# A change to a kernel

A Trainium2 kernel in Tile for eight cores. Each change is traced through the code before it is run; then its result is given, and at the end why.

## The inputs

From the reference program:

~~~python
kernel_name = 'mk_conv_preact_d2_conv_nchw128_3c73a5'
~~~

The reference program's inputs, by name, type and shape, before any split over the cores:

~~~text
x: bfloat16 [8, 128, 256, 256]
L0_conv_theta_s: bfloat16 [128, 2]
L0_conv_w_dw: bfloat16 [128]
L0_conv_w_pw: bfloat16 [128, 128]
L1_conv_w_c1: bfloat16 [128, 512]
L1_conv_b_c1: bfloat16 [128]
L1_conv_bn1_g: bfloat16 [128]
L1_conv_bn1_b: bfloat16 [128]
L1_conv_dw_w: bfloat16 [128, 1, 3, 3]
L1_conv_dw_b: bfloat16 [128]
L1_conv_gn_g: bfloat16 [128]
L1_conv_gn_b: bfloat16 [128]
L1_conv_pw1_w: bfloat16 [128, 128]
L1_conv_pw1_b: bfloat16 [128]
L1_conv_pw2_w: bfloat16 [128, 128]
L1_conv_pw2_b: bfloat16 [128]
L1_conv_w_c2: bfloat16 [512, 128]
L1_conv_b_c2: bfloat16 [512]
L1_conv_bn2_g: bfloat16 [512]
L1_conv_bn2_b: bfloat16 [512]
~~~

## The kernel

This version passes the check below. Parts that the changes do not touch are left out, as marked.

~~~python
import numpy as np
import concourse.bass as bass
from concourse import mybir
from concourse.libnrt import (
    PhysicalAddress,
    get_dma_mask_from_physical,
    logical_to_physical_core_id,
)
f32 = mybir.dt.float32
bf = mybir.dt.bfloat16
A = mybir.ActivationFunctionType
ALU = mybir.AluOpType
ET = mybir.EngineType
PSUM = bass.MemoryType.PSUM
GROUPS = [list(range(8))]
NBLK = 32
def input_shard_spec():
    return {"x": (("core_a", "core_b", "hbm"), None, None, None)}
def _consts():
    c = np.arange(128)
    sel = np.zeros((128, 4, 128), np.float32)
    for g in range(4):
        for m in range(128):
            sel[32 * g + m % 32, g, m] = 1.0
    e32 = (c[:, None] % 32 == np.arange(32)[None, :]).astype(np.float32)
    g4 = (c[:, None] // 4 == c[None, :] // 4).astype(np.float32) / 4.0
    return sel.reshape(128, 512), e32, g4, np.eye(128, dtype=np.float32)
def kernel(tc, ins, outs):
    nc = tc.nc
    V, S, T, PL = nc.vector, nc.scalar, nc.tensor, nc.gpsimd
    out = outs[0]
    xin = ins["x"][:, :, :, :].rearrange("n c h w -> (n c) h w")
    sel_np, e32_np, g4_np, id_np = _consts()
    def cload(tile, arr, name):
        t = nc.inline_tensor(np.ascontiguousarray(arr, dtype=np.float32), name=name)
        nc.gpsimd.dma_start(tile, t[:, :])
    with tc.tile_pool(name="const", bufs=1) as cp, tc.tile_pool(name="big", bufs=1) as bp:
        B = bp.tile([128, NBLK, 2048], bf, name="B")
        ident = cp.tile([128, 128], bf, name="ident")
        ph = cp.tile([128, 128], bf, name="ph")
        mh = cp.tile([128, 128], bf, name="mh")
        g4 = cp.tile([128, 128], f32, name="g4")
        ones = cp.tile([128, 128], f32, name="ones")
        pw2T = cp.tile([128, 128], bf, name="pw2T")
        c2f = cp.tile([128, 4, 128], f32, name="c2f")
        c2b = cp.tile([128, 4, 128], bf, name="c2b")
        wc2 = cp.tile([128, 4, 128], bf, name="wc2")
        Wg1 = cp.tile([128, 4, 128], bf, name="Wg1")
        Wp = cp.tile([128, 4, 128], f32, name="Wp")
        W1s = cp.tile([128, 4, 128], bf, name="W1s")
        D2 = cp.tile([128, 9, 32], bf, name="D2")
        vec = cp.tile([128, 96], f32, name="vec")
        vused = [0]
        def nv(n=1):
            a = vused[0]
            vused[0] += n
            assert vused[0] <= 96
            return vec[:, a : a + n]
        def rstd_of(var, eps):
            r = nv()
            V.tensor_scalar(r, var, eps, None, op0=ALU.add)
            PL.tensor_tensor(r, r, mhalf[:, 0:1], op=ALU.pow)
            return r
        mhalf = nv(4)
        V.memset(mhalf, -0.5)
        dbq = nv(4)
# ... lines 67 to 70 left out
        with tc.tile_pool(name="early", bufs=1) as ep, tc.tile_pool(name="stream", bufs=3) as sp, tc.tile_pool(
            name="psA", bufs=2, space=PSUM
        ) as pp:
            def psbig():
                return pp.tile([128, 4, 512], f32, name="pbig", tag="pbig")
            sel = ep.tile([128, 4, 128], f32, name="sel")
            selb = ep.tile([128, 4, 128], bf, name="selb")
            e32 = ep.tile([128, 32], bf, name="e32")
            D = ep.tile([128, 9, 32], bf, name="D")
            W0wd = ep.tile([128, 128], f32, name="W0wd")
            W0s = ep.tile([128, 128], bf, name="W0s")
            Wq = ep.tile([128, 4, 128], bf, name="Wq")
            stx = ep.tile([128, 128, 6], f32, name="stx")
            raw = ep.tile([128, 128 * 8], bf, name="raw")
            svec = ep.tile([128, 64], bf, name="svec")
            sv = ep.tile([128, 64], f32, name="sv")
            chunks = []
            def load_chunk(k):
                xc = sp.tile([128, 34, 256], bf, name="xc", tag="xc")
                r0 = 32 * k - 1
                lo, hi = max(r0, 0), min(r0 + 34, 256)
                mid = lo + 16
                nc.sync.dma_start(xc[:, lo - r0 : mid - r0, :], xin[:, lo:mid, :])
                nc.sync.dma_start(xc[:, mid - r0 : hi - r0, :], xin[:, mid:hi, :])
                if lo > r0:
                    PL.memset(xc[:, 0:1, :], 0.0)
                if hi < r0 + 34:
                    PL.memset(xc[:, 33:34, :], 0.0)
                return xc
            th = svec[:, 0:2]
            nc.sync.dma_start(th, ins["L0_conv_theta_s"][:, :])
            cload(e32[:], e32_np, "ce32")
            chunks.append(load_chunk(0))
            chunks.append(load_chunk(1))
            def vload(col, name, n=1):
                src = ins[name]
                if n == 1:
                    nc.scalar.dma_start(svec[:, col : col + 1], src[:].rearrange("(c u) -> c u", u=1))
                else:
                    nc.scalar.dma_start(svec[:, col : col + n], src[:].rearrange("(b c) -> c b", c=128))
# ... lines 111 to 145 left out
            V.tensor_copy(sv[:, 2:ncol], svec[:, 2:ncol])
            def vv(nm):
                c0, n = vc[nm]
                return sv[:, c0 : c0 + n]
            wyx = ep.tile([128, 2, 3], f32, name="wyx")
            tmp6 = ep.tile([128, 2, 3], f32, name="tmp6")
# ... lines 152 to 157 left out
            tap = ep.tile([128, 9], f32, name="tap")
            for ky in range(3):
                V.tensor_scalar(tap[:, 3 * ky : 3 * ky + 3], wyx[:, 1, :], wyx[:, 0, ky : ky + 1], None, op0=ALU.mult)
            for t9 in range(9):
                V.tensor_scalar(D[:, t9, :], e32[:], tap[:, t9 : t9 + 1], None, op0=ALU.mult)
            def dw_taps():
                order = [4, 0, 1, 2, 3, 5, 6, 7, 8]
                return [(t9, t9 // 3, t9 % 3 - 1) for t9 in order]
            for k in range(8):
                xc = chunks[k]
                for j in range(4):
                    b = 4 * k + j
                    ps = psbig()
                    pv = ps[:].rearrange("p g (r c) -> p g r c", c=64)
                    for n9, (t9, dy, dx) in enumerate(dw_taps()):
                        for g in range(4):
                            for q in range(4):
                                lo = 64 * q + dx
                                c0, c1 = max(lo, 0), min(lo + 64, 256)
                                T.matmul(
                                    pv[32 * q : 32 * q + 32, g, :, c0 - lo : c1 - lo],
                                    D[32 * g : 32 * g + 32, t9, :],
                                    xc[32 * g : 32 * g + 32, 8 * j + dy : 8 * j + dy + 8, c0:c1],
                                    start=(n9 == 0),
                                    stop=(n9 == 8),
# ... lines 183 to 189 left out
                    S.activation(B[:, b, :], ps[:].rearrange("p a b -> p (a b)"), A.Identity)
                if k + 2 < 8:
                    chunks.append(load_chunk(k + 2))
                if k == 1:
                    pt = psbig()
                    T.matmul(pt[:, 0, 0:128], rw(0), ident[:], start=True, stop=True)
                    for i in range(4):
                        T.matmul(pt[:, 1, 128 * i : 128 * i + 128], rw(1 + i), ident[:], start=True, stop=True)
                    T.matmul(pt[:, 0, 128:256], rw(5), ident[:], start=True, stop=True)
                    T.matmul(pt[:, 0, 256:384], rw(6), ident[:], start=True, stop=True)
                    for i in range(4):
                        T.matmul(pt[:, 2, 128 * i : 128 * i + 128], wc2[:, i, :], ident[:], start=True, stop=True)
                    V.tensor_scalar(W0wd[:], pt[:, 0, 0:128], vv("L0_conv_w_dw"), None, op0=ALU.mult)
                    V.tensor_copy(pw2T[:], pt[:, 0, 256:384])
                    V.tensor_copy(c2f[:].rearrange("p a b -> p (a b)"), pt[:, 2, :])
                    V.tensor_copy(c2b[:].rearrange("p a b -> p (a b)"), pt[:, 2, :])
                    band = ep.tile([128, 4, 128], f32, name="band")
                    V.tensor_copy(band[:].rearrange("p a b -> p (a b)"), pt[:, 1, :])
                    hs = ep.tile([128, 4, 128], f32, name="hs")
                    for i, (u, w, o) in enumerate(
# ... lines 210 to 217 left out
                    pw1T = ep.tile([128, 128], f32, name="pw1T")
                    V.tensor_copy(pw1T[:], pt[:, 0, 128:256])
                    w1r = ep.tile([128, 128], bf, name="w1r")
                    V.tensor_scalar(w1r[:], pw1T[:], vv("L1_conv_gn_g"), None, op0=ALU.mult)
                    w1rf = ep.tile([128, 128], f32, name="w1rf")
                    V.tensor_copy(w1rf[:], w1r[:])
                    rhs2 = ep.tile([128, 2], f32, name="rhs2")
                    V.tensor_copy(rhs2[:, 0:1], vv("L1_conv_dw_b"))
                    V.memset(rhs2[:, 1:2], 1.0)
                    p2 = psbig()
                    for g in range(4):
                        T.matmul(p2[:, 0, 128 * g : 128 * g + 128], selb[:, g, :], w1r[:], start=True, stop=True)
                    T.matmul(p2[:, 1, 0:2], w1rf[:], rhs2[:], start=True, stop=True)
                    T.matmul(p2[:, 1, 2:3], pw1T[:], vv("L1_conv_gn_b"), start=True, stop=True)
                    for g in range(4):
                        T.matmul(p2[:, 2, g : g + 1], sel[:, g, :], vv("L1_conv_dw_b"), start=True, stop=True)
                    V.tensor_copy(Wg1[:].rearrange("p a b -> p (a b)"), p2[:, 0, :])
                    V.tensor_copy(A12, p2[:, 1, 0:2])
                    V.tensor_scalar(A3, p2[:, 1, 2:3], vv("L1_conv_pw1_b"), None, op0=ALU.add)
                    V.tensor_copy(dbq, p2[:, 2, 0:4])
                    V.tensor_copy(bn1g, vv("L1_conv_bn1_g"))
                    V.tensor_copy(bn1b, vv("L1_conv_bn1_b"))
                    V.tensor_copy(bn2g, vv("L1_conv_bn2_g"))
                    V.tensor_copy(bn2b, vv("L1_conv_bn2_b"))
                    for t9 in range(9):
                        V.tensor_scalar(D2[:, t9, :], e32[:], sv[:, dwc + t9 : dwc + t9 + 1], None, op0=ALU.mult)
            def group_stats(mean, var, eps):
                me = nv(2)
                V.tensor_copy(me[:, 0:1], mean)
                V.scalar_tensor_tensor(me[:, 1:2], mean, mean, var, op0=ALU.mult, op1=ALU.add)
                pg = psbig()
                T.matmul(pg[:, 0, 0:2], g4[:], me, start=True, stop=True)
                gm = nv(3)
                V.tensor_copy(gm[:, 0:2], pg[:, 0, 0:2])
                V.scalar_tensor_tensor(gm[:, 2:3], gm[:, 0:1], gm[:, 0:1], gm[:, 1:2], op0=ALU.mult, op1=ALU.subtract)
                V.tensor_scalar(gm[:, 2:3], gm[:, 2:3], -1.0, 0.0, op0=ALU.mult, op1=ALU.max)
                return gm[:, 0:1], rstd_of(gm[:, 2:3], eps)
            def hilo(mean):
                hl = ep.tile([128, 2], bf, name="hl")
                V.tensor_copy(hl[:, 0:1], mean)
                V.tensor_tensor(hl[:, 1:2], mean, hl[:, 0:1], op=ALU.subtract)
                return hl
            mv = nv(2)
            V.bn_aggr(mv, stx[:].rearrange("p a b -> p (a b)"))
            mu1, r1 = group_stats(mv[:, 0:1], mv[:, 1:2], 1e-5)
            V.tensor_scalar(W0s[:], W0wd[:], r1, None, op0=ALU.mult)
            pw = psbig()
            for g in range(4):
                T.matmul(pw[:, 0, 128 * g : 128 * g + 128], selb[:, g, :], W0s[:], start=True, stop=True)
            V.tensor_copy(Wq[:].rearrange("p a b -> p (a b)"), pw[:, 0, :])
            hl1 = hilo(mu1)
# ... lines 269 to 273 left out
            ed = ep.tile([128, 8], f32, name="ed")
# ... lines 275 to 277 left out
            for i, (ky, kx) in enumerate([(0, 0), (0, 2), (2, 0), (2, 2)]):
                V.tensor_scalar(ed[:, 4 + i : 5 + i], tap[:, 3 * ky + kx : 3 * ky + kx + 1], mt, -1.0, op0=ALU.mult, op1=ALU.mult)
            for g in range(4):
                T.matmul(pw[:, 2, 8 * g : 8 * g + 8], sel[:, g, :], ed[:], start=True, stop=True)
            edq = ep.tile([128, 4, 8], f32, name="edq")
            V.tensor_copy(edq[:].rearrange("p a b -> p (a b)"), pw[:, 2, 0:32])
            Bv = B[:].rearrange("p n (g r c) -> p n g r c", g=4, c=64)
            def patch(view, e, shape):
                sc = e
                while len(sc.shape) < len(shape):
                    sc = sc.unsqueeze(len(sc.shape))
                PL.tensor_tensor(view, view, sc.broadcast_to(shape), op=ALU.add)
            patch(Bv[:, 0, :, 0, :], edq[:, :, 0], [128, 4, 64])
            for g in range(4):
                PL.tensor_scalar(Bv[0:32, :, g, :, 0], Bv[0:32, :, g, :, 0], edq[0:32, g, 2:3], None, op0=ALU.add)
                PL.tensor_scalar(Bv[96:128, :, g, :, 63], Bv[96:128, :, g, :, 63], edq[96:128, g, 3:4], None, op0=ALU.add)
            PL.tensor_tensor(Bv[0:32, 0, :, 0, 0], Bv[0:32, 0, :, 0, 0], edq[0:32, :, 4], op=ALU.add)
            PL.tensor_tensor(Bv[96:128, 0, :, 0, 63], Bv[96:128, 0, :, 0, 63], edq[96:128, :, 5], op=ALU.add)
            patch(Bv[:, 31, :, 7, :], edq[:, :, 1], [128, 4, 64])
            PL.tensor_tensor(Bv[0:32, 31, :, 7, 0], Bv[0:32, 31, :, 7, 0], edq[0:32, :, 6], op=ALU.add)
            PL.tensor_tensor(Bv[96:128, 31, :, 7, 63], Bv[96:128, 31, :, 7, 63], edq[96:128, :, 7], op=ALU.add)
            for k in range(8):
                xr = sp.tile([128, 34, 256], bf, name="xc", tag="xc")
                for j in range(4):
                    nc.sync.dma_start(xr[:, 8 * j : 8 * j + 8, :], xin[:, 32 * k + 8 * j : 32 * k + 8 * j + 8, :])
                for j in range(4):
                    b = 4 * k + j
                    ps = psbig()
                    for g in range(4):
                        for q in range(4):
                            T.matmul(
                                ps[:, q, :],
# ... lines 310 to 315 left out
                    for q in range(4):
                        T.matmul(
                            ps[:, q, :],
                            ident[:],
                            xr[:, 8 * j : 8 * j + 8, 64 * q : 64 * q + 64],
                            start=False,
                            stop=True,
                        )
                    for q in range(4):
                        V.bn_stats(stx[:, 4 * b + q, :], ps[:, q, :])
                    S.activation(
                        B[:, b, :].rearrange("p (r q c) -> p q r c", q=4, c=64),
                        ps[:].rearrange("p q (r c) -> p q r c", c=64),
                        A.Identity,
                        bias=bias0,
                    )
            mv2 = nv(2)
            V.bn_aggr(mv2, stx[:].rearrange("p a b -> p (a b)"))
            V.tensor_tensor(mv2[:, 0:1], mv2[:, 0:1], bias0, op=ALU.add)
            mu2, r2 = group_stats(mv2[:, 0:1], mv2[:, 1:2], 1e-5)
            V.tensor_scalar(W1s[:], Wp[:], r2, None, op0=ALU.mult)
            hl2 = hilo(mu2)
            pk = psbig()
            for p in range(4):
                T.matmul(pk[:, 0, 0:2], W1s[:, p, :], hl2[:], start=(p == 0), stop=(p == 3))
            kneg = nv()
            V.tensor_reduce(kneg, pk[:, 0, 0:2], axis=mybir.AxisListType.X, op=ALU.add)
        with tc.tile_pool(name="late", bufs=1) as lp:
            G = lp.tile([128, 8, 2048], bf, name="G")
            sth = lp.tile([128, 32, 6], f32, name="sth")
            every1 = lp.tile([128, 8, 2], f32, name="every1")
            mine1 = lp.tile([128, 2], f32, name="mine1")
            every2 = lp.tile([128, 8, 8], f32, name="every2")
            mine2 = lp.tile([128, 8], f32, name="mine2")
            with tc.tile_pool(name="hp", bufs=1) as hp:
                H = hp.tile([128, 130, 130], bf, name="H")
# ... lines 352 to 354 left out
                PL.memset(H[:, :, 129:130], 0.0)
                def hint(k):
                    return H[:, 1 + 16 * k : 17 + 16 * k, 1:129]
                with tc.tile_pool(name="psB", bufs=2, space=PSUM) as pp:
                    def psbig():
                        return pp.tile([128, 4, 512], f32, name="pbig2", tag="pbig2")
                    for k in range(8):
                        ps = psbig()
                        for j in range(4):
                            blk = B[:, 4 * k + j, :].rearrange("p (r a w d) -> p a d r w", a=2, d=2, w=128)
                            for p in range(4):
                                T.matmul(
                                    ps[:, j, :],
# ... lines 368 to 372 left out
                            V.bn_stats(sth[:, 4 * k + j, :], ps[:, j, :])
                        S.activation(hint(k), ps[:].rearrange("p j (r w) -> p (j r) w", w=128), A.Identity)
# ... lines 375 to 400 left out
                    for k in range(8):
                        ps = psbig()
                        for n9, t9 in enumerate([4, 0, 1, 2, 3, 5, 6, 7, 8]):
                            dy, dx = t9 // 3, t9 % 3
                            for g in range(4):
                                for q in range(4):
                                    T.matmul(
                                        ps[32 * q : 32 * q + 32, g, :],
# ... lines 409 to 414 left out
                        for g in range(4):
                            V.bn_stats(sto[:, g, k, :], ps[:, g, :])
                        S.activation(G[:, k, :], ps[:].rearrange("p a b -> p (a b)"), A.Identity)
# ... lines 418 to 425 left out
                    m2 = nv(2)
                    V.tensor_reduce(m2, mm.rearrange("p (a b) -> p a b", a=2), axis=mybir.AxisListType.X, op=ALU.add)
                    pl = psbig()
                    T.matmul(pl[:, 0, 0:2], ones[:], m2, start=True, stop=True)
                    lm = nv(3)
                    V.tensor_copy(lm[:, 0:2], pl[:, 0, 0:2])
# ... lines 432 to 438 left out
                with tc.tile_pool(name="psC", bufs=1, space=PSUM) as pc, tc.tile_pool(name="ttp", bufs=1) as ttp:
                    TT = [ttp.tile([128, 4, 130], bf, name=f"TT{i}") for i in range(2)]
                    for t_ in TT:
                        V.memset(t_[:, :, 128:129], 1.0)
                    gram = pc.tile([128, 512], f32, name="gram")
                    nt = 0
                    for k in range(8):
                        ps = pc.tile([128, 4, 512], f32, name="pw", tag="pw")
                        for g in range(4):
                            for q in range(4):
                                T.matmul(
                                    ps[:, q, :],
# ... lines 451 to 456 left out
                        S.activation(
                            G[:, k, :].rearrange("p (r q c) -> p q r c", q=4, c=32),
                            ps[:].rearrange("p q (r c) -> p q r c", c=32),
                            A.Gelu,
                            scale=rl,
                            bias=bl,
                        )
                        for m in range(4):
                            pt = pc.tile([128, 4, 128], f32, name="pt", tag="pt", bufs=3)
                            for i in range(4):
                                rr = 4 * m + i
                                T.matmul(pt[:, i, :], G[:, k, 128 * rr : 128 * rr + 128], pw2T[:], start=True, stop=False)
                                T.matmul(pt[:, i, :], H[:, 1 + 16 * k + rr, 1:129], ident[:], start=False, stop=True)
                            tt = TT[nt % 2]
                            V.tensor_copy(tt[:, :, 0:128], pt[:])
                            for i in range(4):
                                T.matmul(
                                    gram[:, 0:129],
                                    tt[:, i, 0:128],
                                    tt[:, i, 0:129],
                                    start=(nt == 0 and i == 0),
                                    stop=(nt == 31 and i == 3),
                                )
                            nt += 1
                    gsb = ttp.tile([128, 129], f32, name="gsb")
                    V.tensor_scalar(gsb[:], gram[:, 0:129], 1.0 / 16384.0, None, op0=ALU.mult)
                    pb = pc.tile([128, 4, 512], f32, name="pw", tag="pw")
                    for i in range(4):
                        T.matmul(pb[:, i, 0:129], c2f[:, i, :], gsb[:], start=True, stop=True)
                    for i in range(4):
                        V.scalar_tensor_tensor(
                            g4[:],
                            pb[:, i, 0:128],
# ... lines 490 to 495 left out
                    V.tensor_copy(mine2[:, 0:4], pb[:, :, 128])
# ... lines 497 to 501 left out
                    for k in range(8):
                        pz = pc.tile([128, 4, 512], f32, name="pw", tag="pw")
                        for j in range(4):
                            T.matmul(pz[:, j, :], pw2T[:], G[:, k, 512 * j : 512 * j + 512], start=True, stop=False)
                            T.matmul(
                                pz[:, j, :],
                                ident[:],
                                H[:, 1 + 16 * k + 4 * j : 5 + 16 * k + 4 * j, 1:129],
                                start=False,
                                stop=True,
                            )
                        if k % 2:
                            V.tensor_copy(G[:, k, :], pz[:].rearrange("p a b -> p (a b)"))
                        else:
                            S.activation(G[:, k, :], pz[:].rearrange("p a b -> p (a b)"), A.Identity)
# ... lines 517 to 528 left out
            with tc.tile_pool(name="fin", bufs=1) as fp, tc.tile_pool(name="psD", bufs=1, space=PSUM) as pd:
                ring = fp.tile([128, 7, 2048], bf, name="ring")
                U = [fp.tile([128, 512], bf, name=f"U{i}") for i in range(4)]
                SG = {(0, 0): "++++", (0, 1): "++--", (1, 0): "+-+-", (1, 1): "+--+"}
                for b in range(NBLK):
                    rhs = G[:, b // 4, 512 * (b % 4) : 512 * (b % 4) + 512]
                    for i in range(4):
                        pz = pd.tile([128, 512], f32, name=f"pc{i}", tag=f"pc{i}")
# ... lines 537 to 539 left out
                    for a in range(2):
                        po = pd.tile([128, 2, 512], f32, name=f"po{a}", tag=f"po{a}")
# ... lines 542 to 548 left out
                with tc.collective(replica_groups=GROUPS, shared_outs=[ring[:]], sems=9) as cc:
                    for arm in tc.SwitchCoreId([ET.Pool, ET.SP], n=256):
                        par = arm.node_id_4 & 1
                        me = arm.logical % 8
                        base = arm.logical % 128 - me
                        def phys(r):
                            return logical_to_physical_core_id(base + r, par, trn_type="TRN2")
                        if me == 0:
# ... lines 557 to 576 left out
                        else:
                            pa = PhysicalAddress.from_phys(phys(0))
                            m = get_dma_mask_from_physical(phys(me), phys(0))
                            for b in range(NBLK):
                                if b:
                                    cc.wait_inc(cc.sems[8], 1, block_collective=True)
                                cc.remote_dma(
                                    ring[:, me - 1, :],
# ... lines 585 to 591 left out
~~~

## The check

Each version is built for the chip and then run in the instruction-level simulator with its race detector on. The run must end, and the outputs must be finite and agree with the reference within bounds. A version can fail by a data race, a semaphore race, a deadlock, NaN or inf, wrong values, a read of memory that it has not written, or a refusal by the build. The simulator fills memory that was never written with NaN and refuses most reads of bytes that still belong to an earlier tile. Tile gives a tile its slot at its first write; tiles of one tag take their slots in the order in which the code first writes them, while other ready work may be reordered; a deadlock over slots is found when the kernel is built. The race detector takes semaphore waits and drains, with what follows from them, as order. Queue order serves between TensorE's matmuls and transposes, except in the row-tile case below; on another engine it does not order a compute instruction's write after an earlier compute instruction's read, whatever the distance. It also counts as data races, when nothing orders them, two engines on one PSUM bank and 32-partition quadrant, reads included; two matmuls from different row tiles of one tiling mode into one bank and quadrant; and two Pool instructions in which different Q7 cores both read or both write the same 16 partitions, the cores being counted from each operand's start partition. A wait on an engine's compute instruction covers its earlier compute instructions. Most reads of SBUF or PSUM bytes last written under another tensor's name are refused, padding included.

## Change 1, to the kernel above

~~~diff
--- before.py
+++ after.py
@@ -46,7 +46,6 @@
         c2b = cp.tile([128, 4, 128], bf, name="c2b")
         wc2 = cp.tile([128, 4, 128], bf, name="wc2")
         Wg1 = cp.tile([128, 4, 128], bf, name="Wg1")
-        Wp = cp.tile([128, 4, 128], f32, name="Wp")
         W1s = cp.tile([128, 4, 128], bf, name="W1s")
         D2 = cp.tile([128, 9, 32], bf, name="D2")
         vec = cp.tile([128, 96], f32, name="vec")
@@ -71,13 +70,17 @@
         with tc.tile_pool(name="early", bufs=1) as ep, tc.tile_pool(name="stream", bufs=3) as sp, tc.tile_pool(
             name="psA", bufs=2, space=PSUM
         ) as pp:
-            def psbig():
-                return pp.tile([128, 4, 512], f32, name="pbig", tag="pbig")
+            def pspair():
+                return pp.tile([128, 2, 512], f32, name="ppair", tag="ppair", bufs=4)
+            def two():
+                a, b = pspair(), pspair()
+                return (a, b), (lambda i: (a, b)[i // 2][:, i % 2, :])
             sel = ep.tile([128, 4, 128], f32, name="sel")
             selb = ep.tile([128, 4, 128], bf, name="selb")
             e32 = ep.tile([128, 32], bf, name="e32")
             D = ep.tile([128, 9, 32], bf, name="D")
             W0wd = ep.tile([128, 128], f32, name="W0wd")
+            Wp = ep.tile([128, 4, 128], f32, name="Wp")
             W0s = ep.tile([128, 128], bf, name="W0s")
             Wq = ep.tile([128, 4, 128], bf, name="Wq")
             stx = ep.tile([128, 128, 6], f32, name="stx")
@@ -100,6 +103,8 @@
             th = svec[:, 0:2]
             nc.sync.dma_start(th, ins["L0_conv_theta_s"][:, :])
             cload(e32[:], e32_np, "ce32")
+            OH = ep.tile([8, 8, 64], bf, name="OH")
+            cload(OH[:].rearrange("p a b -> p (a b)"), np.repeat(np.eye(8), 64, axis=1), "coh")
             chunks.append(load_chunk(0))
             chunks.append(load_chunk(1))
             def vload(col, name, n=1):
@@ -167,15 +172,14 @@
                 xc = chunks[k]
                 for j in range(4):
                     b = 4 * k + j
-                    ps = psbig()
-                    pv = ps[:].rearrange("p g (r c) -> p g r c", c=64)
+                    pss, pq = two()
                     for n9, (t9, dy, dx) in enumerate(dw_taps()):
                         for g in range(4):
                             for q in range(4):
                                 lo = 64 * q + dx
                                 c0, c1 = max(lo, 0), min(lo + 64, 256)
                                 T.matmul(
-                                    pv[32 * q : 32 * q + 32, g, :, c0 - lo : c1 - lo],
+                                    pq(g)[32 * q : 32 * q + 32].rearrange("p (r c) -> p r c", c=64)[:, :, c0 - lo : c1 - lo],
                                     D[32 * g : 32 * g + 32, t9, :],
                                     xc[32 * g : 32 * g + 32, 8 * j + dy : 8 * j + dy + 8, c0:c1],
                                     start=(n9 == 0),
@@ -187,22 +191,25 @@
                             stx[:, 4 * b + r, :],
                             xc[:, 1 + 8 * j + 2 * r : 3 + 8 * j + 2 * r, :].rearrange("p a b -> p (a b)"),
                         )
-                    S.activation(B[:, b, :], ps[:].rearrange("p a b -> p (a b)"), A.Identity)
+                    for h in range(2):
+                        S.activation(
+                            B[:, b, 1024 * h : 1024 * h + 1024], pss[h][:].rearrange("p a b -> p (a b)"), A.Identity
+                        )
                 if k + 2 < 8:
                     chunks.append(load_chunk(k + 2))
                 if k == 1:
-                    pt = psbig()
+                    pt, pt2 = pspair(), pspair()
                     T.matmul(pt[:, 0, 0:128], rw(0), ident[:], start=True, stop=True)
                     for i in range(4):
                         T.matmul(pt[:, 1, 128 * i : 128 * i + 128], rw(1 + i), ident[:], start=True, stop=True)
                     T.matmul(pt[:, 0, 128:256], rw(5), ident[:], start=True, stop=True)
                     T.matmul(pt[:, 0, 256:384], rw(6), ident[:], start=True, stop=True)
                     for i in range(4):
-                        T.matmul(pt[:, 2, 128 * i : 128 * i + 128], wc2[:, i, :], ident[:], start=True, stop=True)
+                        T.matmul(pt2[:, 0, 128 * i : 128 * i + 128], wc2[:, i, :], ident[:], start=True, stop=True)
                     V.tensor_scalar(W0wd[:], pt[:, 0, 0:128], vv("L0_conv_w_dw"), None, op0=ALU.mult)
                     V.tensor_copy(pw2T[:], pt[:, 0, 256:384])
-                    V.tensor_copy(c2f[:].rearrange("p a b -> p (a b)"), pt[:, 2, :])
-                    V.tensor_copy(c2b[:].rearrange("p a b -> p (a b)"), pt[:, 2, :])
+                    V.tensor_copy(c2f[:].rearrange("p a b -> p (a b)"), pt2[:, 0, :])
+                    V.tensor_copy(c2b[:].rearrange("p a b -> p (a b)"), pt2[:, 0, :])
                     band = ep.tile([128, 4, 128], f32, name="band")
                     V.tensor_copy(band[:].rearrange("p a b -> p (a b)"), pt[:, 1, :])
                     hs = ep.tile([128, 4, 128], f32, name="hs")
@@ -224,17 +231,17 @@
                     rhs2 = ep.tile([128, 2], f32, name="rhs2")
                     V.tensor_copy(rhs2[:, 0:1], vv("L1_conv_dw_b"))
                     V.memset(rhs2[:, 1:2], 1.0)
-                    p2 = psbig()
+                    p2, p3 = pspair(), pspair()
                     for g in range(4):
                         T.matmul(p2[:, 0, 128 * g : 128 * g + 128], selb[:, g, :], w1r[:], start=True, stop=True)
                     T.matmul(p2[:, 1, 0:2], w1rf[:], rhs2[:], start=True, stop=True)
                     T.matmul(p2[:, 1, 2:3], pw1T[:], vv("L1_conv_gn_b"), start=True, stop=True)
                     for g in range(4):
-                        T.matmul(p2[:, 2, g : g + 1], sel[:, g, :], vv("L1_conv_dw_b"), start=True, stop=True)
+                        T.matmul(p3[:, 0, g : g + 1], sel[:, g, :], vv("L1_conv_dw_b"), start=True, stop=True)
                     V.tensor_copy(Wg1[:].rearrange("p a b -> p (a b)"), p2[:, 0, :])
                     V.tensor_copy(A12, p2[:, 1, 0:2])
                     V.tensor_scalar(A3, p2[:, 1, 2:3], vv("L1_conv_pw1_b"), None, op0=ALU.add)
-                    V.tensor_copy(dbq, p2[:, 2, 0:4])
+                    V.tensor_copy(dbq, p3[:, 0, 0:4])
                     V.tensor_copy(bn1g, vv("L1_conv_bn1_g"))
                     V.tensor_copy(bn1b, vv("L1_conv_bn1_b"))
                     V.tensor_copy(bn2g, vv("L1_conv_bn2_g"))
@@ -245,7 +252,7 @@
                 me = nv(2)
                 V.tensor_copy(me[:, 0:1], mean)
                 V.scalar_tensor_tensor(me[:, 1:2], mean, mean, var, op0=ALU.mult, op1=ALU.add)
-                pg = psbig()
+                pg = pspair()
                 T.matmul(pg[:, 0, 0:2], g4[:], me, start=True, stop=True)
                 gm = nv(3)
                 V.tensor_copy(gm[:, 0:2], pg[:, 0, 0:2])
@@ -261,7 +268,7 @@
             V.bn_aggr(mv, stx[:].rearrange("p a b -> p (a b)"))
             mu1, r1 = group_stats(mv[:, 0:1], mv[:, 1:2], 1e-5)
             V.tensor_scalar(W0s[:], W0wd[:], r1, None, op0=ALU.mult)
-            pw = psbig()
+            pw = pspair()
             for g in range(4):
                 T.matmul(pw[:, 0, 128 * g : 128 * g + 128], selb[:, g, :], W0s[:], start=True, stop=True)
             V.tensor_copy(Wq[:].rearrange("p a b -> p (a b)"), pw[:, 0, :])
@@ -277,65 +284,63 @@
                 V.tensor_scalar(ed[:, i : i + 1], wyx[:, ax, k : k + 1], mt, None, op0=ALU.mult)
             for i, (ky, kx) in enumerate([(0, 0), (0, 2), (2, 0), (2, 2)]):
                 V.tensor_scalar(ed[:, 4 + i : 5 + i], tap[:, 3 * ky + kx : 3 * ky + kx + 1], mt, -1.0, op0=ALU.mult, op1=ALU.mult)
-            for g in range(4):
-                T.matmul(pw[:, 2, 8 * g : 8 * g + 8], sel[:, g, :], ed[:], start=True, stop=True)
-            edq = ep.tile([128, 4, 8], f32, name="edq")
-            V.tensor_copy(edq[:].rearrange("p a b -> p (a b)"), pw[:, 2, 0:32])
-            Bv = B[:].rearrange("p n (g r c) -> p n g r c", g=4, c=64)
-            def patch(view, e, shape):
-                sc = e
-                while len(sc.shape) < len(shape):
-                    sc = sc.unsqueeze(len(sc.shape))
-                PL.tensor_tensor(view, view, sc.broadcast_to(shape), op=ALU.add)
-            patch(Bv[:, 0, :, 0, :], edq[:, :, 0], [128, 4, 64])
-            for g in range(4):
-                PL.tensor_scalar(Bv[0:32, :, g, :, 0], Bv[0:32, :, g, :, 0], edq[0:32, g, 2:3], None, op0=ALU.add)
-                PL.tensor_scalar(Bv[96:128, :, g, :, 63], Bv[96:128, :, g, :, 63], edq[96:128, g, 3:4], None, op0=ALU.add)
-            PL.tensor_tensor(Bv[0:32, 0, :, 0, 0], Bv[0:32, 0, :, 0, 0], edq[0:32, :, 4], op=ALU.add)
-            PL.tensor_tensor(Bv[96:128, 0, :, 0, 63], Bv[96:128, 0, :, 0, 63], edq[96:128, :, 5], op=ALU.add)
-            patch(Bv[:, 31, :, 7, :], edq[:, :, 1], [128, 4, 64])
-            PL.tensor_tensor(Bv[0:32, 31, :, 7, 0], Bv[0:32, 31, :, 7, 0], edq[0:32, :, 6], op=ALU.add)
-            PL.tensor_tensor(Bv[96:128, 31, :, 7, 63], Bv[96:128, 31, :, 7, 63], edq[96:128, :, 7], op=ALU.add)
+            edb = ep.tile([128, 8], bf, name="edb")
+            V.tensor_copy(edb[:], ed[:])
+            pe = pspair()
+            T.matmul(pe[0:8, 0, 0:128], edb[:], W0s[:], start=True, stop=True)
+            EO = ep.tile([8, 128], bf, name="EO")
+            V.tensor_copy(EO[:], pe[0:8, 0, 0:128])
+            def edge(dst, j, n):
+                T.matmul(dst, EO[:], OH[:, j, 0:n], start=False, stop=False)
             for k in range(8):
                 xr = sp.tile([128, 34, 256], bf, name="xc", tag="xc")
                 for j in range(4):
                     nc.sync.dma_start(xr[:, 8 * j : 8 * j + 8, :], xin[:, 32 * k + 8 * j : 32 * k + 8 * j + 8, :])
                 for j in range(4):
                     b = 4 * k + j
-                    ps = psbig()
+                    pss, pq = two()
                     for g in range(4):
                         for q in range(4):
                             T.matmul(
-                                ps[:, q, :],
+                                pq(q),
                                 Wq[32 * q : 32 * q + 32, g, :],
                                 B[32 * q : 32 * q + 32, b, 512 * g : 512 * g + 512],
                                 start=(g == 0),
                                 stop=False,
                                 tile_position=(32 * q, 0),
                             )
+                    edge(pq(0)[:, 0:512:64], 2, 8)
+                    edge(pq(3)[:, 63:512:64], 3, 8)
+                    for bb, o_, je, jl, jr in ((0, 0, 0, 4, 5), (NBLK - 1, 448, 1, 6, 7)):
+                        if b == bb:
+                            for q in range(4):
+                                edge(pq(q)[:, o_ : o_ + 64], je, 64)
+                            edge(pq(0)[:, o_ : o_ + 1], jl, 1)
+                            edge(pq(3)[:, o_ + 63 : o_ + 64], jr, 1)
                     for q in range(4):
                         T.matmul(
-                            ps[:, q, :],
+                            pq(q),
                             ident[:],
                             xr[:, 8 * j : 8 * j + 8, 64 * q : 64 * q + 64],
                             start=False,
                             stop=True,
                         )
-                    for q in range(4):
-                        V.bn_stats(stx[:, 4 * b + q, :], ps[:, q, :])
-                    S.activation(
-                        B[:, b, :].rearrange("p (r q c) -> p q r c", q=4, c=64),
-                        ps[:].rearrange("p q (r c) -> p q r c", c=64),
-                        A.Identity,
-                        bias=bias0,
-                    )
+                    for h in range(2):
+                        for q in (2 * h, 2 * h + 1):
+                            V.bn_stats(stx[:, 4 * b + q, :], pq(q))
+                        S.activation(
+                            B[:, b, :].rearrange("p (r q c) -> p q r c", q=4, c=64)[:, 2 * h : 2 * h + 2],
+                            pss[h][:].rearrange("p q (r c) -> p q r c", c=64),
+                            A.Identity,
+                            bias=bias0,
+                        )
             mv2 = nv(2)
             V.bn_aggr(mv2, stx[:].rearrange("p a b -> p (a b)"))
             V.tensor_tensor(mv2[:, 0:1], mv2[:, 0:1], bias0, op=ALU.add)
             mu2, r2 = group_stats(mv2[:, 0:1], mv2[:, 1:2], 1e-5)
             V.tensor_scalar(W1s[:], Wp[:], r2, None, op0=ALU.mult)
             hl2 = hilo(mu2)
-            pk = psbig()
+            pk = pspair()
             for p in range(4):
                 T.matmul(pk[:, 0, 0:2], W1s[:, p, :], hl2[:], start=(p == 0), stop=(p == 3))
             kneg = nv()
@@ -356,22 +361,30 @@
                 def hint(k):
                     return H[:, 1 + 16 * k : 17 + 16 * k, 1:129]
                 with tc.tile_pool(name="psB", bufs=2, space=PSUM) as pp:
-                    def psbig():
-                        return pp.tile([128, 4, 512], f32, name="pbig2", tag="pbig2")
+                    def pspair():
+                        return pp.tile([128, 2, 512], f32, name="ppair2", tag="ppair2", bufs=4)
+                    def two():
+                        a, b = pspair(), pspair()
+                        return (a, b), (lambda i: (a, b)[i // 2][:, i % 2, :])
                     for k in range(8):
-                        ps = psbig()
+                        pss, pq = two()
                         for j in range(4):
                             blk = B[:, 4 * k + j, :].rearrange("p (r a w d) -> p a d r w", a=2, d=2, w=128)
                             for p in range(4):
                                 T.matmul(
-                                    ps[:, j, :],
+                                    pq(j),
                                     W1s[:, p, :],
                                     blk[:, p // 2, p % 2, :, :],
                                     start=(p == 0),
                                     stop=(p == 3),
                                 )
-                            V.bn_stats(sth[:, 4 * k + j, :], ps[:, j, :])
-                        S.activation(hint(k), ps[:].rearrange("p j (r w) -> p (j r) w", w=128), A.Identity)
+                            V.bn_stats(sth[:, 4 * k + j, :], pq(j))
+                            if j % 2:
+                                S.activation(
+                                    hint(k)[:, 8 * (j // 2) : 8 * (j // 2) + 8, :],
+                                    pss[j // 2][:].rearrange("p j (r w) -> p (j r) w", w=128),
+                                    A.Identity,
+                                )
                     mv3 = nv(2)
                     V.bn_aggr(mv3, sth[:].rearrange("p a b -> p (a b)"))
                     V.tensor_tensor(mine1[:, 0:1], mv3[:, 0:1], kneg, op=ALU.subtract)
@@ -399,22 +412,25 @@
                         S.activation(hint(k), hint(k), A.Gelu, scale=sc1, bias=bi1)
                     sto = sth[:].rearrange("p (g k) s -> p g k s", g=4)
                     for k in range(8):
-                        ps = psbig()
+                        pss, pq = two()
                         for n9, t9 in enumerate([4, 0, 1, 2, 3, 5, 6, 7, 8]):
                             dy, dx = t9 // 3, t9 % 3
                             for g in range(4):
                                 for q in range(4):
                                     T.matmul(
-                                        ps[32 * q : 32 * q + 32, g, :],
+                                        pq(g)[32 * q : 32 * q + 32],
                                         D2[32 * g : 32 * g + 32, t9, :],
                                         H[32 * g : 32 * g + 32, 16 * k + dy : 16 * k + dy + 16, 32 * q + dx : 32 * q + dx + 32],
                                         start=(n9 == 0),
                                         stop=(n9 == 8),
                                         tile_position=(32 * g, 32 * q),
                                     )
-                        for g in range(4):
-                            V.bn_stats(sto[:, g, k, :], ps[:, g, :])
-                        S.activation(G[:, k, :], ps[:].rearrange("p a b -> p (a b)"), A.Identity)
+                        for h in range(2):
+                            for g in (2 * h, 2 * h + 1):
+                                V.bn_stats(sto[:, g, k, :], pq(g))
+                            S.activation(
+                                G[:, k, 1024 * h : 1024 * h + 1024], pss[h][:].rearrange("p a b -> p (a b)"), A.Identity
+                            )
                     mo = nv(8)
                     mov = mo.rearrange("p (g s) -> p g s", s=2)
                     for g in range(4):
@@ -425,7 +441,7 @@
                     V.tensor_tensor(mm[:, 4:8], mm[:, 4:8], mov[:, :, 1], op=ALU.add)
                     m2 = nv(2)
                     V.tensor_reduce(m2, mm.rearrange("p (a b) -> p a b", a=2), axis=mybir.AxisListType.X, op=ALU.add)
-                    pl = psbig()
+                    pl = pspair()
                     T.matmul(pl[:, 0, 0:2], ones[:], m2, start=True, stop=True)
                     lm = nv(3)
                     V.tensor_copy(lm[:, 0:2], pl[:, 0, 0:2])
@@ -437,83 +453,101 @@
                     V.tensor_tensor(bl, A12[:, 0:1], bl, op=ALU.subtract)
                     V.scalar_tensor_tensor(bl, bl, rl, A3, op0=ALU.mult, op1=ALU.add)
                 with tc.tile_pool(name="psC", bufs=1, space=PSUM) as pc, tc.tile_pool(name="ttp", bufs=1) as ttp:
-                    TT = [ttp.tile([128, 4, 130], bf, name=f"TT{i}") for i in range(2)]
+                    TT = [ttp.tile([128, 4, 130], bf, name=f"TT{i}") for i in range(3)]
                     for t_ in TT:
                         V.memset(t_[:, :, 128:129], 1.0)
                     gram = pc.tile([128, 512], f32, name="gram")
-                    nt = 0
-                    for k in range(8):
-                        ps = pc.tile([128, 4, 512], f32, name="pw", tag="pw")
+                    def pw1(k):
+                        pss = [pc.tile([128, 2, 512], f32, name="pw", tag="pw", bufs=2) for _ in range(2)]
                         for g in range(4):
                             for q in range(4):
                                 T.matmul(
-                                    ps[:, q, :],
+                                    pss[q // 2][:, q % 2, :],
                                     Wg1[32 * q : 32 * q + 32, g, :],
                                     G[32 * q : 32 * q + 32, k, 512 * g : 512 * g + 512],
                                     start=(g == 0),
                                     stop=(g == 3),
                                     tile_position=(32 * q, 0),
                                 )
-                        S.activation(
-                            G[:, k, :].rearrange("p (r q c) -> p q r c", q=4, c=32),
-                            ps[:].rearrange("p q (r c) -> p q r c", c=32),
-                            A.Gelu,
-                            scale=rl,
-                            bias=bl,
-                        )
+                        for h in range(2):
+                            S.activation(
+                                G[:, k, :].rearrange("p (r q c) -> p q r c", q=4, c=32)[:, 2 * h : 2 * h + 2],
+                                pss[h][:].rearrange("p q (r c) -> p q r c", c=32),
+                                A.Gelu,
+                                scale=rl,
+                                bias=bl,
+                            )
+                    lag = []
+                    def gram_one():
+                        nt, tt = lag.pop(0)
+                        for i in range(4):
+                            T.matmul(
+                                gram[:, 0:129],
+                                tt[:, i, 0:128],
+                                tt[:, i, 0:129],
+                                start=(nt == 0 and i == 0),
+                                stop=(nt == 31 and i == 3),
+                            )
+                    pw1(0)
+                    for k in range(8):
+                        if k < 7:
+                            pw1(k + 1)
                         for m in range(4):
+                            nt = 4 * k + m
                             pt = pc.tile([128, 4, 128], f32, name="pt", tag="pt", bufs=3)
                             for i in range(4):
                                 rr = 4 * m + i
                                 T.matmul(pt[:, i, :], G[:, k, 128 * rr : 128 * rr + 128], pw2T[:], start=True, stop=False)
                                 T.matmul(pt[:, i, :], H[:, 1 + 16 * k + rr, 1:129], ident[:], start=False, stop=True)
-                            tt = TT[nt % 2]
+                            tt = TT[nt % 3]
                             V.tensor_copy(tt[:, :, 0:128], pt[:])
-                            for i in range(4):
-                                T.matmul(
-                                    gram[:, 0:129],
-                                    tt[:, i, 0:128],
-                                    tt[:, i, 0:129],
-                                    start=(nt == 0 and i == 0),
-                                    stop=(nt == 31 and i == 3),
-                                )
-                            nt += 1
+                            lag.append((nt, tt))
+                            if len(lag) > 2:
+                                gram_one()
+                    while lag:
+                        gram_one()
                     gsb = ttp.tile([128, 129], f32, name="gsb")
                     V.tensor_scalar(gsb[:], gram[:, 0:129], 1.0 / 16384.0, None, op0=ALU.mult)
-                    pb = pc.tile([128, 4, 512], f32, name="pw", tag="pw")
+                    pbs = [pc.tile([128, 2, 512], f32, name="pw", tag="pw", bufs=2) for _ in range(2)]
                     for i in range(4):
-                        T.matmul(pb[:, i, 0:129], c2f[:, i, :], gsb[:], start=True, stop=True)
+                        T.matmul(pbs[i // 2][:, i % 2, 0:129], c2f[:, i, :], gsb[:], start=True, stop=True)
                     for i in range(4):
                         V.scalar_tensor_tensor(
                             g4[:],
-                            pb[:, i, 0:128],
+                            pbs[i // 2][:, i % 2, 0:128],
                             1.0,
                             wc2[:, i, :],
                             op0=ALU.mult,
                             op1=ALU.mult,
                             accum_out=mine2[:, 4 + i : 5 + i],
                         )
-                    V.tensor_copy(mine2[:, 0:4], pb[:, :, 128])
+                    for h in range(2):
+                        V.tensor_copy(mine2[:, 2 * h : 2 * h + 2], pbs[h][:, :, 128])
                     with tc.collective(replica_groups=GROUPS, shared_outs=[every2[:]], sems=1) as cc:
                         inc = cc.remote_dma_broadcast_einops(
                             every2[:], mine2[:], remote_sem=cc.sems[0], repeat="R p f -> S p R f"
                         )
                         cc.wait_inc(cc.sems[0], inc, acquire=[every2[:]])
                     for k in range(8):
-                        pz = pc.tile([128, 4, 512], f32, name="pw", tag="pw")
-                        for j in range(4):
-                            T.matmul(pz[:, j, :], pw2T[:], G[:, k, 512 * j : 512 * j + 512], start=True, stop=False)
-                            T.matmul(
-                                pz[:, j, :],
-                                ident[:],
-                                H[:, 1 + 16 * k + 4 * j : 5 + 16 * k + 4 * j, 1:129],
-                                start=False,
-                                stop=True,
-                            )
-                        if k % 2:
-                            V.tensor_copy(G[:, k, :], pz[:].rearrange("p a b -> p (a b)"))
-                        else:
-                            S.activation(G[:, k, :], pz[:].rearrange("p a b -> p (a b)"), A.Identity)
+                        for h in range(2):
+                            pz = pc.tile([128, 2, 512], f32, name="pw", tag="pw", bufs=2)
+                            for j in range(2):
+                                jj = 2 * h + j
+                                T.matmul(
+                                    pz[:, j, :], pw2T[:], G[:, k, 512 * jj : 512 * jj + 512], start=True, stop=False
+                                )
+                                T.matmul(
+                                    pz[:, j, :],
+                                    ident[:],
+                                    H[:, 1 + 16 * k + 4 * jj : 5 + 16 * k + 4 * jj, 1:129],
+                                    start=False,
+                                    stop=True,
+                                )
+                            dst = G[:, k, 1024 * h : 1024 * h + 1024]
+                            if h:
+                                V.tensor_copy(dst, pz[:].rearrange("p a b -> p (a b)"))
+                            else:
+                                S.activation(dst, pz[:].rearrange("p a b -> p (a b)"), A.Identity)
                     t8 = nv(8)
                     V.tensor_reduce(t8, every2[:].rearrange("p r f -> p f r"), axis=mybir.AxisListType.X, op=ALU.add)
                     V.tensor_scalar(t8, t8, 0.125, None, op0=ALU.mult)
~~~

### Trace

1. Hunks in order.
- `Wp` moves from the const pool to the early pool.
- `psbig` (4 banks, two slots) becomes `pspair` (2 banks, `bufs=4`), with `two()` giving `pss` and `pq`.
- `OH` [8, 8, 64] bf16 is added and loaded by `cload`.
- The first depthwise loop writes `pq(g)`, and its evacuation is split in two.
- The k == 1 weight block uses `pt`, `pt2`, `p2`, `p3`.
- `pg`, `pw` and `pk` become pairs.
- `edq` and all Pool patches of `B` go. `edb`, `pe`, `EO` and `edge` matmuls come in, inside the open groups of the second loop, whose evacuation is halved.
- psB gets the same pair scheme.
- psC gets `pw` [128, 2, 512] with two slots, a three-deep `TT`, `pw1(k + 1)` ahead, and a lagged `gram`.
- `pbs` and the final `pz` loop are halved.

2. PSUM space. psA holds 4 pairs of 2 banks, which is 8. psB is the same. psC holds `gram` 1, `pw` 2 × 2 and `pt` 3, again 8. All fit exactly.

3. SBUF in the early phase, bytes per partition. Const without `Wp`: 9152. `B`: 131072. Stream: 3 × 17408 = 52224. Early, printed tiles padded to 32 B: 13056 through `sv` with `Wp` included, `OH` 1024, `wyx`/`tmp6`/`tap` 128, `band` and `hs` 4096, `pw1T`/`w1r`/`w1rf`/`rhs2` 1312, `hl`/`ed`/`edb` 96, `EO` 256, so 19968. The sum is 212416 against about 212,800 (about 208 KiB). Left-out lines could allocate more, so the printed total fits by about 400 bytes and no more can be said.

4. SBUF in the late phase. Const and `B` are 140224, the late pool 33920, `H` 33824, `TT` 3 × 1056 = 3168, `gsb` 544: 211680, which fits. The last printed read of `Wp` is `V.tensor_scalar(W1s[:], Wp[:], r2, ...)`, still inside the early pool. Its writer is in left-out lines of that scope.

5. Slot order of `ppair`. At k = 0, j = 0, the first write goes to `pq(0)` (a), then `pq(2)` (b), in call order. The k == 1 block writes `pt` before `pt2`, and `p2` before `p3`. With four slots and each pair read out before its turn returns, no cycle appears. `pw[:, 0, :]` is in range; left-out lines on `pw` cannot be judged.

6. First depthwise loop, row tiles. `pq(g)` takes `D[32 * g : 32 * g + 32, ...]`, so bank g is written only from row tile g; q chooses the column quadrant. Is any bank shared by two row tiles here? No: g fixes both bank and row. The same holds for `D2` in psB.

7. Edge arithmetic. `np.repeat(np.eye(8), 64, axis=1)` is [8, 512], and row p of `OH[:, j, :]` is 1 only where p == j. `pe[0:8]` = `edb.T @ W0s`, so `EO[j, m]` is the sum over channels of ed times W0s. `edge(dst, j, n)` adds `EO[j, m]` to n columns. Left: `pq(0)[:, 0:512:64]` is 8 elements, column 0 of 8 rows. Right: `63:512:64`, also 8. Top offset 0, bottom offset 448 = row 7, corners 4 to 7. These match the removed patches, and linearity moves the correction past the matmul. `start=False` adds, since the g == 0 matmuls set the bits of every column. The values agree apart from rounding.

8. Operands. `EO` and `OH` are bf16 in SBUF on partitions 0–7, and `cload` casts on the gpsimd queue, which the Trainium skill allows only there. `EO` is written by `V.tensor_copy` before use and `OH` by its DMA.

9. Edge matmuls and row tiles. The group writes `pq(q)` from `Wq[32 * q : 32 * q + 32, g, :]` with `tile_position=(32 * q, 0)`: bank q comes from row tile q, 32 rows by 128 columns. After g = 3 the queue reads q = 0, 1, 2, 3, then `edge(pq(0)...)`, then `edge(pq(3)...)`. The edge operands start at partition 0 with K = 8. The Trainium skill's tensor-engine page says that the row of a tile position follows from where the operands start in SBUF, in strips of 32. Eight rows therefore land in row tile 0, and M = 128 takes all columns: the same 32 × 128 mode as the `Wq` matmuls.

10. Bank by bank. For `pq(0)`, `Wq` is row 0 and edge is row 0: one row tile, queue order serves. For `pq(3)`, `Wq` is row tile 96 and edge is row tile 0, into the same bank and all four quadrants, two instructions apart. Does anything wait between them? Both are TensorE, and only queue order stands between them; the intervening `edge(pq(0))` is itself row tile 0 and carries no wait on the `Wq` matmul at 96. The Trainium skill's PSUM page states that different row tiles must not access one bank at the same time, and that software must synchronise them.

11. Could a full-array matmul separate them? `ident` (K = 128) comes only after the edges, for each q. So no. At b = 0 the block `for q in range(4): edge(pq(q)[:, 0:64], je, 64)` adds the same conflict on banks 1 and 2. At a middle b = 16 only `pq(0)` and `pq(3)` get edges, and bank 3 still conflicts; b = 31 repeats b = 0. The one escape is a K = 8 matmul without `tile_position` being built in full-array mode; the printed lines do not show that.

12. Remaining places. Lagged gram: at nt = 2 the lag is 3, so `gram_one` takes nt 0; the copy for nt = 3 into `TT[0]` follows that read in program order, and Tile adds the wait. `start` falls on nt 0, `stop` on nt 31 after the drain. `pw1(k + 1)` writes only `G[:, k + 1]`, in place after all 16 matmuls read it. `pbs` covers i = 0..3, and `mine2[:, 2h : 2h + 2]` fills 0:4. The halved `pz` reads `G[:, k, 1024h...]` before overwriting it. Removing the Pool patches leaves `B` written by ScalarE and read by TensorE, a dependence Tile tracks.

13. Weighing. The early SBUF total is tight but the printed part fits. The riskiest new access is `edge(pq(3)[:, 63:512:64], 3, 8)`, directly behind row tile 96 in the same bank with nothing to order the two. It recurs in each of the 32 blocks on any schedule. The forecast is a data race between row tiles in a PSUM bank.

Verdict before the run: it fails with a data race (chance of passing: 22 in 100).

### Result

The version failed with a data race.

~~~text
concourse.bass_interp.WorkerRaceCondition: Worker process crashed during simulation: 1 (exit code 1), 2 (exit code 1), 3 (exit code 1), 4 (exit code 1), 5 (exit code 1), 6 (exit code 1), 7 (exit code 1), 8 (exit code 1)
Worker 1 raised bass_rust.PsumBankConflict: PSUM bank conflict (core 0): PE WRITE(ppair_5187) and the earlier PE WRITE(ppair_5187) both use PSUM bank 3, partitions 0-31, and nothing orders them: the earlier instruction is PE instruction #9297 and engine PE is only synchronized with PE instructions through #9265. PSUM collision: two Tensor Engine matmuls from different row tiles (stationary operands at SBUF partitions 96 and 0, tiling mode 32x128) write the same PSUM bank quadrant (partitions 0-127 and 0-127) without ordering. The PE array runs different row tiles of one tiling mode concurrentl [cut]
Prior Instruction I-5203 :  PE Matmult out=[dt.float32@ppair_5187_set+512:[[1024, 128], [1, 512]]] in=[dt.bfloat16@B_100_set+6292992:[[65536, 32], [1, 512]], dt.bfloat16@Wq_131_set+49536:[[512, 32], [1, 128]]] start_tensor_calc=False stop_tensor_calc=False tile_size=(32, 128) tile_position=(96, 0) ldweights=False  layer=timed_kernel
Current Instruction I-5205 :  PE Matmult out=[dt.float32@ppair_5187_set+575:[[1024, 128], [64, 8]]] in=[dt.bfloat16@OH_138_set+192:[[512, 8], [1, 8]], dt.bfloat16@EO_5179_set:[[128, 8], [1, 128]]] start_tensor_calc=False stop_tensor_calc=False tile_size=(32, 128) tile_position=(0, 0) ldweights=False  layer=timed_kernel
Prior Instruction Traceback:
File "kernel.py", line 304, in kernel
T.matmul(
Current Instruction Traceback:
File "kernel.py", line 313, in kernel_k
~~~

## Trying a fix

Steps 9 and 10 found it: prior I-5203 is the `Wq` matmul at (96, 0), current I-5205 the `OH`/`EO` edge at (0, 0), both in bank 3 of `ppair_5187`. Zero-padding to 128 rows gives every edge the full array, as `ident` has, curing step 11's banks too.

~~~diff
--- before.py
+++ after.py
@@ -104,6 +104,6 @@
             nc.sync.dma_start(th, ins["L0_conv_theta_s"][:, :])
             cload(e32[:], e32_np, "ce32")
-            OH = ep.tile([8, 8, 64], bf, name="OH")
-            cload(OH[:].rearrange("p a b -> p (a b)"), np.repeat(np.eye(8), 64, axis=1), "coh")
+            OH = ep.tile([128, 8, 64], bf, name="OH")
+            cload(OH[:].rearrange("p a b -> p (a b)"), np.repeat(np.eye(128, 8), 64, axis=1), "coh")
             chunks.append(load_chunk(0))
             chunks.append(load_chunk(1))
@@ -289,6 +289,7 @@
             pe = pspair()
             T.matmul(pe[0:8, 0, 0:128], edb[:], W0s[:], start=True, stop=True)
-            EO = ep.tile([8, 128], bf, name="EO")
-            V.tensor_copy(EO[:], pe[0:8, 0, 0:128])
+            EO = ep.tile([128, 128], bf, name="EO")
+            V.memset(EO[:], 0.0)
+            V.tensor_copy(EO[0:8, :], pe[0:8, 0, 0:128])
             def edge(dst, j, n):
                 T.matmul(dst, EO[:], OH[:, j, 0:n], start=False, stop=False)
~~~

With K = 128 and M = 128 every edge leaves the 32x128 mode, in the same way as the `ident` matmuls that follow `Wq` matmuls in the passing kernel. Rows 8 to 127 of both operands are written zeros, so the sums stay the same. Bytes per partition do not grow. The remaining risks are a later fault hidden behind this race and the bf16 rounding of `EO`; both look smaller than the evidence for the cure. Chance of passing: 84 in 100.

The patched version passed the check.

The pass confirms the cause: with 128-row operands no edge is another row tile of the 32x128 mode, so the patch cures the fault at bank 3, `jr` edges included, and at the `je` edges into banks 1 to 3. The `jl` edges write only the bank of `pq(0)`, where the `Wq` matmuls and the edges were both row tile 0, so they had no such fault. The bank 3 of the message is PSUM bank 3, the second of the two banks of `ppair_5187`. It gives up the small operands: `OH` and `EO` now hold 120 zero rows each. No chip run was made. No other printed place needs the mend.

## Why change 1 failed

The rule is in the message and on the Trainium skill's PSUM page: matmuls from different row tiles of one tiling mode may run at once and must not share a bank and quadrant without synchronisation. Before the change, each bank of the second loop saw one row tile and then a K = 128 `ident` matmul.

The fault is real on a chip: for such a pair the skill records error 1004 at four or more columns per matmul, and silently wrong sums at one or two.

The trace in hindsight. The forecast was right. Step 10 decided it, and the byte sums 212416 and 211680 and the bank counts recount correctly. The result settles the doubt in step 11: the edge was built with tile size (32, 128) at (0, 0), not full-array. Step 9's claim that eight rows use the 32-row mode went beyond the start-partition rule, and the message confirms it. Steps 3, 4 and 5 leaned on left-out lines for other early allocations, the writer of `Wp` and later uses of `pw`; the pass of the patched version shows that none of these failed the check. Step 11's conflict on banks 1 and 2 at b = 0 follows from the same lines, but no message names it.

To carry over. When a small-K matmul is added to an accumulation group built from row tiles, find its tiling mode from its K and M and its row tile from its operands' start partition, and compare both with those of the other matmuls into the same bank and quadrant. Queue order does not separate different row tiles of one mode.
